# A change to a kernel

A Trainium2 kernel in raw Bass. Each change is traced through the code before it is run; then its result is given, and at the end why.

## The inputs

From the reference program:

~~~python
kernel_name = 'mk_seq_preln_d1_jaxref_r8_7ce3b1'
~~~

The reference program's inputs, by name, type and shape:

~~~text
L0_attn_x: float32 [4, 1024, 128]
L0_attn_Wqkv: float32 [128, 384]
L0_attn_Wout: float32 [128, 128]
L0_ffn_group_centroids: float32 [8, 128]
L0_ffn_expert_centroids: float32 [32, 128]
L0_ffn_bias: float32 [32]
L0_ffn_wg: float32 [32, 128, 256]
L0_ffn_wu: float32 [32, 128, 256]
L0_ffn_wd: float32 [32, 256, 128]
L0_ffn_sg: float32 [128, 256]
L0_ffn_su: float32 [128, 256]
L0_ffn_sd: float32 [256, 128]
~~~

## The kernel

This version passes the check below. Parts that the changes do not touch are left out, as marked.

~~~python
from collections import namedtuple
from contextlib import ExitStack
import concourse.bass as bass
from concourse import mybir
F32 = mybir.dt.float32
F32R = mybir.dt.float32r
BF16 = mybir.dt.bfloat16
U32 = mybir.dt.uint32
ALU = mybir.AluOpType
ACT = mybir.ActivationFunctionType
AX = mybir.AxisListType
P = 128
H, DH, WIN = 16, 8, 64
HALF = DH // 2
STRIP = 64
NS = P // STRIP
NG = H // NS
Q_HI, Q_MID, Q_LO = slice(0, 7, 3), slice(1, 5, 3), slice(2, 3)
K_HI, K_MID, K_LO = slice(0, 3), slice(3, 5), slice(6, 7)
PEN_ROW = 7 * DH
NU = H // 4
NEG = -1e30
NE, NGR, TOPG, TOPK = 32, 8, 4, 4
EPG = NE // NGR
FF = 256
EPS = 1e-5
Tile = namedtuple("Tile", "n half b")
def tile_of(half, b):
    return Tile(2 * half + b, half, b)
def constants(N, T):
# ... lines 31 to 46 left out
    fields = {
# ... lines 48 to 56 left out
        "numbers": np.tile(np.arange(NE), (P, 1)),
        "pair": ((np.arange(N // P)[None, :, None] * P + p[:, None, None]) * TOPK + np.arange(TOPK)).reshape(P, -1),
    }
    at, where = 0, {}
# ... lines 61 to 64 left out
def block_kernel(nc, x, w_qkv, w_out, group_c, expert_c, bias, w_g, w_u, w_d, s_g, s_u, s_d, const, out, where, cap):
    BT, T, D = x.shape
    N = BT * T
    NT = N // P
    NSLOT = NE * cap
    ST = cap // P
    SPAN = P + WIN
    ROW = D + 1
    OOB = float(1 << 20)
    QK_SCALE = float(DH) ** -0.5
    CH = cap // 2
    SHARED_EARLY = N // 1024
# ... lines 77 to 79 left out
    slots_d = nc.dram_tensor("expert_slots", [NSLOT, ROW], F32, kind="Internal").ap()
    pairs_d = nc.dram_tensor("pair_results", [N * TOPK, D], F32, kind="Internal").ap()
    slots_v = slots_d.rearrange("(e p j) c -> e p (j c)", p=P, j=ST)
    pairs_v = pairs_d.rearrange("(t p k) d -> t p (k d)", p=P, k=TOPK)
    with ExitStack() as ctx:
        def sb(name, shape, dt=F32):
            return ctx.enter_context(nc.sbuf_tensor(name, shape, dt))
        def sem(name):
            return ctx.enter_context(nc.semaphore(name))
        bank = [ctx.enter_context(nc.psum_tensor(f"bank{i}", [P, 512], F32)) for i in range(8)]
        x_all = sb("x_all", [P, NT, D])
# ... lines 91 to 93 left out
        def field(name):
            at, n = where[name]
            return cst[:, at:at + n]
# ... lines 97 to 109 left out
        comb_mv = sb("comb_mv", [P, 2, P], BF16)
# ... lines 111 to 113 left out
        centT = sb("centT", [P, NGR + NE])
# ... lines 115 to 121 left out
        pout = sb("pout", [P, 2, 3])
# ... lines 123 to 131 left out
        kT = sb("kT", [P, 2, NG, SPAN], BF16)
# ... lines 133 to 142 left out
        xfe = sb("xfe", [P, 2, TOPK, ROW])
        xfT = sb("xfT", [P, 2, P])
        sc = sb("sc", [P, NGR + NE])
# ... lines 146 to 170 left out
        wgu = sb("wgu", [P, 2, 2, FF])
        wdn = sb("wdn", [P, 2, 2, D])
        sact = sb("sact", [P, 2, 2, 512])
        fill = sb("fill", [P, ST, ROW])
        xg = sb("xg", [P, 2, ST, ROW])
        xgT = sb("xgT", [P, 2, cap])
        hact = sb("hact", [P, 2, 2, cap])
        yout = sb("yout", [P, 2, ST, D])
        ypair = sb("ypair", [P, 2, ST])
        yidx = sb("yidx", [P, 2, ST], U32)
        rload = sb("rload", [P, 4, TOPK, D])
        names = """const_loaded x_first x_loaded attn_w_loaded w_loaded cent_loaded fill_done zero_done filled zeroed
        cent_sum cent_len cent_unit centT_done centT_evac casts
        ln1 ln2 pow_done xn_ready xnT_done xnT_evac qkv_done rope_ab rope_r v_evac
        v_prev split_hi split_rest split_mid split_lo qkT_done qT_evac kT_evac k_prev p1_scores p1_reduced negm mT_done mT_evac
        p2_scores exp_done pv_done pv_evac pvT_done recip onorm oT_done oT_evac wout_done x1_ready xf_ready xfe_id
        xfT_done xfT_evac xfT_kept router_done sc_ready route gate_exp gate_done sel_ready acc_ready pos_done
        pos_read slots slot_ready sh_gu sh_act sh_mul sh_down sh_added
        xgT_done xgT_evac gu_done h_act h_mul down_done y_evac ypair_ready yidx_ready comb_step stored""".split()
        S = namedtuple("Semaphores", names)(*[sem(n) for n in names])
        dispatched = [sem(f"dispatched{b}") for b in range(2)]
        wgu_arrived = [sem(f"wgu_arrived{b}") for b in range(2)]
        wdn_arrived = [sem(f"wdn_arrived{b}") for b in range(2)]
        xg_arrived = [sem(f"xg_arrived{b}") for b in range(2)]
        y_sent = [sem(f"y_sent{b}") for b in range(2)]
        r_arrived = [sem(f"r_arrived{b}") for b in range(4)]
        def wait(eng, s, value):
            if not (isinstance(value, int) and value < 1):
                eng.wait_ge(s, value)
        def hold(eng):
            eng.nop(nofuse=True)
        def attention_steps(eng, step):
            FIRST = 6
            LAST = FIRST + (NT - 1 - FIRST) // 2 * 2
            def straight(tau):
                step(tau, *[tile_of((tau - k) // 2, (tau - k) % 2) if 0 <= tau - k < NT else None
                            for k in range(-1, 5)])
            for tau in range(-1, FIRST):
                straight(tau)
            with eng.Fori(0, (LAST - FIRST) // 2) as i:
                for c in range(2):
                    step(2 * i + (FIRST + c), *[tile_of(i + (FIRST + c - k) // 2, (FIRST + c - k) % 2)
                                                for k in range(-1, 5)])
            for tau in range(LAST, NT + 4):
                straight(tau)
        def lagged_steps(eng, step, count, ahead):
            FIRST = 3
            LAST = FIRST + (count - 1 - FIRST) // 2 * 2
            lags = range(-1 if ahead else 0, 2)
            def straight(n):
                step(*[tile_of((n - k) // 2, (n - k) % 2) if 0 <= n - k < count else None for k in lags])
# ... lines 222 to 228 left out
        def shared_steps(step, start, end):
            for m in range(start, end + 1):
                step(tile_of(m // 2, m % 2) if m < end else None,
                     tile_of((m - 1) // 2, (m - 1) % 2) if m > start else None)
        block = ctx.enter_context(nc.Block())
        @block.sync
        def _(sp):
            sp.dma_start(cst[:, :], const).then_inc(S.const_loaded, 16)
            sp.dma_start(x_all[:, 0:4, :], x_v[:, 0:4, :]).then_inc(S.x_first, 16)
            def load_wgu(e, c):
                sp.dma_start(wgu[:, c, 0], w_g[e]).then_inc(wgu_arrived[c], 16)
                sp.dma_start(wgu[:, c, 1], w_u[e]).then_inc(wgu_arrived[c], 16)
            def load_wdn(e, c):
                sp.dma_start(wdn[:, c], w_d[e].rearrange("(h p) n -> p h n", p=P)).then_inc(wdn_arrived[c], 16)
            def load_slots(e, c):
                sp.dma_start(xg[:, c].rearrange("p j c -> p (j c)"), slots_v[e]).then_inc(xg_arrived[c], 16)
# ... lines 245 to 278 left out
        def _(pool):
# ... lines 280 to 283 left out
            g.memset(rload[:, 0], 0.0).then_inc(S.zero_done, 1)
            pool.wait_ge(S.cent_sum, 1)
            pool.wait_ge(S.cent_len, 1)
            g.tensor_scalar(cent_n[:, 1:2], cent_n[:, 0:1], 1e-24, None, ALU.max).then_inc(S.cent_len, 1)
            pool.wait_ge(S.cent_len, 2)
            g.tensor_tensor(cent_n[:, 2:3], cent_n[:, 1:2], mhalf[0:NGR + NE, 0:1], ALU.pow).then_inc(S.cent_len, 1)
            def step(tau, tn, tf, tp, ts, tw, tr):
                if tf is not None:
                    b = tf.b
                    pool.wait_ge(S.rope_ab, 3 * tf.n + 3)
                    wait(pool, S.split_hi, 2 * (tf.n - 1))
                    wait(pool, S.split_rest, tf.n - 1)
                    g.tensor_tensor(rr[:, b], ra[:, :], rb[:, :], ALU.add).then_inc(S.rope_r, 1)
                if tr is not None:
                    pool.wait_ge(S.xfT_evac, tr.n + 1)
                    hold(pool)
                    g.tensor_copy(xfT_all[:, bass.ts(tr.n, P)], xfT[:, tr.b]).then_inc(S.xfT_kept, 1)
                if tw is not None or tn is not None:
                    lo, hi = (0 if tn is not None else 1), (3 if tw is not None else 1)
                    c = tn.b if tn is not None else tw.b
                    if tn is not None:
                        pool.wait_ge(S.ln1, 3 * tn.n + 3)
                    if tw is not None:
                        pool.wait_ge(S.ln2, 6 * tw.n + 6)
                    if isinstance(tau, int) and tau == -1:
                        pool.wait_ge(S.cent_len, 1)
                    g.tensor_tensor(pout[:, c, lo:hi], pin[:, c, lo:hi], mhalf[:, lo:hi], ALU.pow)\
                     .then_inc(S.pow_done, 1)
                if tf is not None:
                    pool.wait_ge(S.split_mid, 2 * tf.n + 2)
                    r = r1[:, :].rearrange("p (w h d) -> p w h d", w=2, h=H)
                    g.tensor_tensor(qk[:, tf.b, 0, :, 2, :], r[:, 0], qk[:, tf.b, 0, :, 4, :], ALU.subtract)\
                     .then_inc(S.split_lo, 1)
                    g.tensor_tensor(qk[:, tf.b, 1, :, 6, :], r[:, 1], qk[:, tf.b, 1, :, 4, :], ALU.subtract)\
                     .then_inc(S.split_lo, 1)
                if tw is not None:
                    wait(pool, dispatched[tw.b], 16 * TOPK * tw.half)
                    hold(pool)
                    g.tensor_copy(xfe[:, tw.b, :, D:ROW], pair[:, bass.ds(tw.n, 1), :].rearrange("p o k -> p k o"))\
                     .then_inc(S.xfe_id, 1)
                if tr is not None:
                    if isinstance(tr.n, int) and tr.n == 0:
                        pool.wait_ge(S.filled, 16 * NE)
                    pool.wait_ge(S.slot_ready, tr.n + 1)
                    pool.wait_ge(S.xfe_id, tr.n + 1)
                    pool.wait_ge(S.xf_ready, tr.n + 1)
                    hold(pool)
                    for k in range(TOPK):
                        g.indirect_dma_start(
                            out=slots_d, out_offset=bass.IndirectOffsetOnAxis(ap=sidx[:, tr.b, k:k + 1], axis=0),
                            in_=xfe[:, tr.b, k, :], in_offset=None, bounds_check=NSLOT - 1,
                            oob_is_err=False).then_inc(dispatched[tr.b], 16)
            attention_steps(pool, step)
            pool.wait_ge(S.zeroed, 16 * NT)
            with pool.Fori(0, NE // 2) as i:
                for c in range(2):
                    e = 2 * i + c
                    pool.wait_ge(S.yidx_ready, e + 1)
                    pool.wait_ge(S.y_evac, 2 * e + 2)
                    hold(pool)
                    for j in range(ST):
                        g.indirect_dma_start(
# ... lines 346 to 349 left out
        def _(act):
            a = nc.scalar
            act.dma_start(cent[0:NGR, :], group_c).then_inc(S.cent_loaded, 16)
            act.dma_start(cent[NGR:NGR + NE, :], expert_c).then_inc(S.cent_loaded, 16)
            act.dma_start(wqkv[:, :], w_qkv).then_inc(S.attn_w_loaded, 16)
            act.dma_start(wout[:, :], w_out).then_inc(S.attn_w_loaded, 16)
            act.dma_start(bias_b[:, :], bias.rearrange("(o e) -> o e", o=1).broadcast_to([P, NE]))\
               .then_inc(S.attn_w_loaded, 16)
            act.dma_start(x_all[:, 4:NT, :], x_v[:, 4:NT, :]).then_inc(S.x_loaded, 16)
            act.dma_start(sgw[:, :], s_g).then_inc(S.w_loaded, 16)
            act.dma_start(suw[:, :], s_u).then_inc(S.w_loaded, 16)
            act.dma_start(sdw[:, :, :], s_d.rearrange("(c p) n -> p c n", c=2)).then_inc(S.w_loaded, 16)
            act.wait_ge(S.cent_loaded, 32)
            a.activation(cent_sq[:, :], cent[:, :], ACT.Square, accum_out=cent_n[:, 0:1]).then_inc(S.cent_sum, 1)
            def step(tau, tn, tf, tp, ts, tw, tr):
                if tr is not None:
                    act.wait_ge(S.xfT_done, tr.n + 1)
                    wait(act, S.router_done, tr.n - 1)
                    wait(act, S.xfT_kept, tr.n - 1)
                    a.copy(xfT[:, tr.b], bank[4][:, 3 * D:3 * D + P]).then_inc(S.xfT_evac, 1)
                if tf is not None:
                    act.wait_ge(S.xnT_done, tf.n + 1)
                    wait(act, S.qkv_done, tf.n - 1)
                    a.copy(xnT[:, tf.b], bank[3][:, 2 * P:3 * P]).then_inc(S.xnT_evac, 1)
                if tw is not None:
                    act.wait_ge(S.oT_done, tw.n + 1)
                    wait(act, S.wout_done, tw.n - 1)
                    a.copy(oT[:, tw.b], bank[3][:, 0:P]).then_inc(S.oT_evac, 1)
                def high_parts(w):
                    if tf is not None:
                        act.wait_ge(S.rope_r, tf.n + 1)
                        wait(act, S.qkT_done, 2 * (tf.n - 1))
                        wait(act, S.split_lo, 2 * (tf.n - 1))
                        a.copy(qk[:, tf.b, w, :, (Q_HI, K_HI)[w], :],
                               rr[:, tf.b, w * D:(w + 1) * D].rearrange("p (h d) -> p h d", h=H)
                               .unsqueeze(2).broadcast_to([P, H, 3, DH])).then_inc(S.split_hi, 1)
                def exponentials(u):
                    if ts is not None:
                        wait(act, S.pv_done, ts.n - 1)
                        act.wait_ge(S.p2_scores, NU * ts.n + (u + 1))
                        a.activation(pt[:, ts.b, u], bank[2 + u % 2][:, :], ACT.Exp, scale=QK_SCALE)\
                         .then_inc(S.exp_done, 1)
                exponentials(0)
                high_parts(0)
                high_parts(1)
                exponentials(1)
                exponentials(2)
                exponentials(3)
                if tr is not None:
                    act.wait_ge(S.route, 12 * tr.n + 10)
                    wait(act, S.gate_done, 2 * (tr.n - 1))
                    a.activation(ex4[:, tr.b], ed4[:, tr.b], ACT.Exp, accum_out=exs[:, tr.b]).then_inc(S.gate_exp, 1)
                if ts is not None:
                    act.wait_ge(S.pv_done, ts.n + 1)
                    wait(act, S.pvT_done, ts.n - 1)
                    a.copy(pvT[:, ts.b], bank[7][:, :]).then_inc(S.pv_evac, 1)
                if tf is not None:
                    b = tf.b
                    v = bank[4][:, 2 * D:3 * D].rearrange("p (h d) -> p h d", h=H)
                    act.wait_ge(S.rope_ab, 3 * tf.n + 3)
                    wait(act, S.pv_done, tf.n - 1)
                    wait(act, S.v_prev, tf.n - 1)
                    a.copy(v_cur[:, b, :, 0:DH], v).then_inc(S.v_evac, 1)
                    a.copy(v_mix[WIN:P, b, :, 0:DH], v[0:WIN]).then_inc(S.v_evac, 1)
                    if not isinstance(tf.n, int) or tf.n:
                        act.wait_ge(S.v_evac, 2 * tf.n)
                        a.copy(v_mix[0:WIN, b, :, 0:DH], v_cur[WIN:P, 1 - b, :, 0:DH]).then_inc(S.v_prev, 1)
                    wait(act, S.p2_scores, NU * (tf.n - 1))
                    act.wait_ge(S.qkT_done, 2 * tf.n + 1)
                    a.copy(qT[:, b], bank[5][:, :].bitcast(BF16).rearrange("p (g t) -> p g t", g=NG))\
                     .then_inc(S.qT_evac, 1)
                    act.wait_ge(S.qkT_done, 2 * tf.n + 2)
                    wait(act, S.k_prev, tf.n - 1)
                    a.copy(kT[:, b, :, WIN:SPAN], bank[6][:, :].bitcast(BF16).rearrange("p (g t) -> p g t", g=NG))\
                     .then_inc(S.kT_evac, 1)
            attention_steps(act, step)
            def shared_step(m, _):
                if m is not None:
                    for h in range(2):
                        act.wait_ge(S.sh_gu, 4 * m.n + (2 * h + 1))
                        wait(act, S.sh_down, m.n - 1)
                        a.activation(sact[:, m.b, h], bank[h][:, :], ACT.Silu).then_inc(S.sh_act, 1)
            shared_steps(shared_step, 0, SHARED_EARLY)
            def expert_step(_, e, ed):
                def silu(ch):
                    for h in range(2):
                        act.wait_ge(S.gu_done, 8 * e.n + (4 * ch + 2 * h + 1))
                        a.activation(hact[:, e.b, h, ch * CH:(ch + 1) * CH], bank[2 + h][:, 0:CH], ACT.Silu)\
                         .then_inc(S.h_act, 1)
                if e is not None:
# ... lines 440 to 452 left out
            with act.Fori(0, NT // 2) as i:
                act.wait_ge(S.comb_step, 2 * TOPK * (i + 1))
                act.dma_start(out_v[:, bass.ds(2 * i, 2), :], x_all[:, bass.ds(2 * i, 2), :]).then_inc(S.stored, 16)
            act.wait_ge(S.stored, 16 * NT // 2)
        @block.tensor
        def _(pe):
# ... lines 459 to 465 left out
            def step(tau, tn, tf, tp, ts, tw, tr):
                def first_scores(u):
                    s, g4 = u % NS, u // NS * 4
                    bk = bank[u % 2]
                    wait(pe, S.p1_reduced, NU * tp.n + (u - 1) if not isinstance(tp.n, int) or tp.n else u - 1)
                    if u == 1:
                        wait(pe, S.mT_evac, tp.n)
                    mm(bk[:, :].rearrange("p (c j) -> p c j", c=4), ident_b[:, :],
                       maskq_b[:, :].unsqueeze(1).broadcast_to([P, 4, P]), start=True, stop=False,
# ... lines 475 to 483 left out
                def second_scores(u):
                    s, g4 = u % NS, u // NS * 4
                    bk = bank[2 + u % 2]
                    wait(pe, S.exp_done, NU * ts.n + (u - 1) if not isinstance(ts.n, int) or ts.n else u - 1)
                    for c in range(4):
                        mm(bk[:, c * P:(c + 1) * P], comb_st[0:WIN + 3 * H, NS * (g4 + c) + s, :],
                           comb_mv[0:WIN + 3 * H, ts.b, :], start=(c == 0), stop=False, skip_group_check=True)
                    rows = slice(STRIP * s, STRIP * (s + 1))
                    for c in range(4):
                        for hb in range(2):
                            at = c * P + hb * WIN
                            last = mm(bk[:, at:at + WIN], kT[rows, ts.b, g4 + c, hb * WIN:hb * WIN + P],
                                      qT[rows, ts.b, g4 + c, hb * WIN:(hb + 1) * WIN], start=False,
                                      stop=(c == 3 and hb == 1), skip_group_check=True)
                    last.then_inc(S.p2_scores, 1)
                def weighted_values(u):
                    pe.wait_ge(S.exp_done, NU * ts.n + (u + 1))
                    for c in range(4):
                        h = NS * (u // NS * 4 + c) + u % NS
                        for hb in range(2):
                            vals = (v_cur if hb else v_mix)[:, ts.b, h, :]
                            at = c * P + hb * WIN
                            to = h // 4 * P + hb * WIN
                            last = mm(bank[7][32 * (h % 4):32 * (h % 4 + 1), to:to + WIN], vals,
                                      pt[:, ts.b, u, at:at + WIN], start=True, stop=True)
                    return last
                if tr is not None:
                    pe.wait_ge(S.xf_ready, tr.n + 1)
                    pe.wait_ge(S.v_evac, min(2 * (tr.n + 4), 2 * NT) if isinstance(tr.n, int) else 2 * (tr.n + 4))
                    nc.tensor.transpose(bank[4][:, 3 * D:3 * D + P], xfe[:, tr.b, 0, 0:D], ident[:, :])\
                      .then_inc(S.xfT_done, 1)
                if tf is not None:
                    pe.wait_ge(S.xn_ready, tf.n + 1)
                    wait(pe, S.exp_done, NU * (tf.n - 2))
                    nc.tensor.transpose(bank[3][:, 2 * P:3 * P], xn[:, tf.b], ident[:, :]).then_inc(S.xnT_done, 1)
                if tw is not None:
                    pe.wait_ge(S.pv_evac, tw.n + 1)
                    pe.wait_ge(S.exp_done, NU * tw.n + NU)
                    for q in range(4):
                        last = nc.tensor.transpose(bank[2][:, q * P:(q + 1) * P], pvT[:, tw.b, q * P:(q + 1) * P],
                                                   ident[:, :])
                    last.then_inc(S.pvT_done, 1)
                if tr is not None:
                    pe.wait_ge(S.xfT_evac, tr.n + 1)
                    pe.wait_ge(S.kT_evac, min(tr.n + 4, NT) if isinstance(tr.n, int) else tr.n + 4)
                    wait(pe, S.pos_read, tr.n)
                    mm(bank[6][:, 0:NGR + NE], xfT[:, tr.b], centT[:, :], start=True, stop=True)\
                      .then_inc(S.router_done, 1)
                if tf is not None:
                    pe.wait_ge(S.xnT_evac, tf.n + 1)
                    wait(pe, S.v_evac, 2 * tf.n)
                    if tr is not None:
                        pe.wait_ge(S.xfT_evac, tr.n + 1)
                    mm(bank[4][:, 0:3 * D], xnT[:, tf.b], wqkv[:, :], start=True, stop=True).then_inc(S.qkv_done, 1)
                if tp is not None:
                    pe.wait_ge(S.qT_evac, tp.n + 1)
                    pe.wait_ge(S.kT_evac, tp.n + 1)
                    wait(pe, S.k_prev, tp.n)
                    first_scores(0)
                if tw is not None:
                    pe.wait_ge(S.onorm, tw.n + 1)
                    if tf is not None:
                        pe.wait_ge(S.xnT_evac, tf.n + 1)
                    nc.tensor.transpose(bank[3][:, 0:P], on[:, tw.b], ident[:, :]).then_inc(S.oT_done, 1)
                if tp is not None:
                    first_scores(1)
                if tw is not None:
                    pe.wait_ge(S.oT_evac, tw.n + 1)
                    mm(bank[3][:, P:2 * P], oT[:, tw.b], wout[:, :], start=True, stop=True).then_inc(S.wout_done, 1)
                if tp is not None:
                    first_scores(2)
                if ts is not None:
                    pe.wait_ge(S.mT_evac, ts.n + 1)
                    wait(pe, S.onorm, ts.n)
                    second_scores(0)
                if tp is not None:
                    first_scores(3)
                if ts is not None:
                    wait(pe, S.x1_ready, ts.n)
                    if tf is not None:
                        pe.wait_ge(S.xnT_evac, tf.n + 1)
                    second_scores(1)
                    second_scores(2)
                    second_scores(3)
                if tr is not None:
                    pe.wait_ge(S.sel_ready, tr.n + 1)
                    wait(pe, S.acc_ready, tr.n)
                    pe.wait_ge(S.sc_ready, tr.n + 1)
                    mm(bank[6][:, P:P + NE], before_b[:, :], msel[:, tr.b], start=True, stop=False)
                    mm(bank[6][:, P:P + NE], ones_b[:, :], macc[:, tr.b], start=False, stop=True)\
                      .then_inc(S.pos_done, 1)
                if ts is not None:
                    pe.wait_ge(S.v_evac, 2 * ts.n + 2)
                    wait(pe, S.v_prev, ts.n)
                    wait(pe, S.pv_evac, ts.n)
                    for u in range(NU):
                        last = weighted_values(u)
                    last.then_inc(S.pv_done, 1)
                if tp is not None:
                    pe.wait_ge(S.p1_reduced, NU * tp.n + NU)
                    pe.wait_ge(S.negm, 4 * tp.n + 4)
                    hold(pe)
                    nc.tensor.transpose(bank[1][:, :].bitcast(BF16)[0:3 * H, 0:P],
                                        mp[:, tp.b].rearrange("p c h -> p (c h)"), ident_b[:, :])\
                      .then_inc(S.mT_done, 1)
                if tf is not None:
                    pe.wait_ge(S.split_hi, 2 * tf.n + 2)
                    pe.wait_ge(S.split_lo, 2 * tf.n + 2)
                    wait(pe, S.qT_evac, tf.n)
                    for w in range(2):
                        if w and tr is not None:
                            pe.wait_ge(S.pos_read, tr.n + 1)
                        for gg in range(NG):
                            last = nc.tensor.transpose(
                                bank[5 + w][:, :].bitcast(BF16)[:, gg * P:(gg + 1) * P],
                                qk[:, tf.b, w, NS * gg:NS * (gg + 1)].rearrange("p h c d -> p (h c d)"),
                                ident_b[:, :])
                        last.then_inc(S.qkT_done, 1)
            attention_steps(pe, step)
            pe.wait_ge(S.w_loaded, 16 * 3)
            pe.wait_ge(S.mT_evac, NT)
            pe.wait_ge(S.v_evac, 2 * NT)
            pe.wait_ge(S.pos_read, NT)
            pe.wait_ge(S.xfT_kept, NT)
            pe.wait_ge(S.x1_ready, NT)
            def shared_step(m, md):
                if m is not None:
                    for h in range(2):
                        cols = slice(h * P, (h + 1) * P)
                        wait(pe, S.sh_act, 2 * m.n + (h - 1) if not isinstance(m.n, int) or m.n else 0)
                        mm(bank[h][:, :], sgw[:, cols], xfT_all[:, bass.ts(m.n, 512)], start=True, stop=True)\
                          .then_inc(S.sh_gu, 1)
                        wait(pe, S.sh_mul, 2 * m.n + (h - 1) if not isinstance(m.n, int) or m.n else 0)
                        mm(bank[2 + h][:, :], suw[:, cols], xfT_all[:, bass.ts(m.n, 512)], start=True, stop=True)\
                          .then_inc(S.sh_gu, 1)
                if md is not None:
                    pe.wait_ge(S.sh_mul, 2 * md.n + 2)
                    wait(pe, S.sh_added, md.n - 1)
                    for j in range(4):
                        for h in range(2):
                            last = mm(bank[4 + md.b][:, j * D:(j + 1) * D], sact[:, md.b, h, j * P:(j + 1) * P],
                                      sdw[:, h, :], start=(h == 0), stop=(h == 1))
                    last.then_inc(S.sh_down, 1)
            shared_steps(shared_step, 0, SHARED_EARLY)
            pe.wait_ge(S.sh_added, SHARED_EARLY)
            def expert_step(en, e, ed):
                def gate_up(ch):
                    for h in range(2):
                        for w in range(2):
                            wait(pe, (S.h_act, S.h_mul)[w],
                                 4 * e.n + (2 * ch + h - 1) if not isinstance(e.n, int) or e.n else 2 * ch + h - 1)
                            mm(bank[2 + 2 * w + h][:, 0:CH], wgu[:, e.b, w, h * P:(h + 1) * P],
                               xgT[:, e.b, ch * CH:(ch + 1) * CH], start=True, stop=True).then_inc(S.gu_done, 1)
                if e is not None:
                    pe.wait_ge(wgu_arrived[e.b], 32 * (e.half + 1))
# ... lines 639 to 665 left out
        def _(dve):
# ... lines 667 to 683 left out
                v.tensor_copy(before_b[:, :], field("before")),
# ... lines 685 to 693 left out
            dve.wait_ge(S.cent_len, 3)
            v.tensor_scalar(cent_sq[:, :], cent[:, :], cent_n[:, 2:3], None, ALU.mult).then_inc(S.cent_unit, 1)
            dve.wait_ge(S.centT_done, 1)
            v.tensor_copy(centT[:, :], bank[0][:, 0:NGR + NE]).then_inc(S.centT_evac, 1)
            dve.wait_ge(S.x_first, 16)
            dve.wait_ge(S.attn_w_loaded, 16 * 3)
            def step(tau, tn, tf, tp, ts, tw, tr):
                def maxima(u):
                    m = mx[:, tp.b].rearrange("p (g s) -> p g s", s=NS)
                    s, g4 = u % NS, u // NS * 4
                    dve.wait_ge(S.p1_scores, NU * tp.n + (u + 1))
                    v.tensor_reduce(m[:, g4:g4 + 4, s], bank[u % 2][:, :].rearrange("p (c j) -> p c j", c=4),
                                    AX.X, ALU.max).then_inc(S.p1_reduced, 1)
                R = 12
# ... lines 708 to 710 left out
                def weight_sums():
                    dve.wait_ge(S.pvT_done, tw.n + 1)
                    wait(dve, S.onorm, tw.n)
                    v.reciprocal(rec[:, :], pv[:, :, DH]).then_inc(S.recip, 1)
                def over_sums():
                    dve.wait_ge(S.recip, tw.n + 1)
                    wait(dve, S.oT_done, tw.n - 1)
                    v.tensor_tensor(on[:, tw.b].rearrange("p (h d) -> p h d", h=H), pv[:, :, 0:DH],
                                    rec[:, :].unsqueeze(2).broadcast_to([P, H, DH]), ALU.mult).then_inc(S.onorm, 1)
                def add_attention():
                    dve.wait_ge(S.wout_done, tw.n + 1)
                    v.tensor_tensor(row(tw), row(tw), bank[3][:, P:2 * P], ALU.add).then_inc(S.x1_ready, 1)
                def second_stats():
                    dve.wait_ge(S.x1_ready, tw.n + 1)
                    hold(dve)
                    v.bn_stats(st2[:, :], row(tw)).then_inc(S.ln2, 1)
                def second_mean():
                    dve.wait_ge(S.ln2, 6 * tw.n + 1)
                    hold(dve)
                    v.bn_aggr(mv2[:, tw.b], st2[:, :]).then_inc(S.ln2, 1)
                def second_var():
                    dve.wait_ge(S.ln2, 6 * tw.n + 2)
                    v.tensor_scalar(pin[:, tw.b, 1:2], mv2[:, tw.b, 1:2], EPS, None, ALU.add).then_inc(S.ln2, 1)
                def length_a():
                    dve.wait_ge(S.ln2, 6 * tw.n + 3)
                    v.reciprocal(ve[:, 0:1], pin[:, tw.b, 1:2]).then_inc(S.ln2, 1)
                def length_b():
                    dve.wait_ge(S.ln2, 6 * tw.n + 4)
                    v.tensor_scalar(ve[:, 1:2], ve[:, 0:1], mv2[:, tw.b, 1:2], float(D), ALU.mult, ALU.mult)\
                     .then_inc(S.ln2, 1)
                def length_c():
                    dve.wait_ge(S.ln2, 6 * tw.n + 5)
                    v.tensor_scalar(pin[:, tw.b, 2:3], ve[:, 1:2], 1e-24, None, ALU.max).then_inc(S.ln2, 1)
                def second_norm():
                    dve.wait_ge(S.pow_done, tau + 2)
                    wait(dve, dispatched[tw.b], 16 * TOPK * tw.half)
                    wait(dve, S.xfT_done, tw.n - 1)
                    v.tensor_scalar(xfe[:, tw.b, :, 0:D], x_all[:, bass.ds(tw.n, 1), :].broadcast_to([P, TOPK, D]),
                                    mv2[:, tw.b, 0:1], pout[:, tw.b, 1:2], ALU.subtract, ALU.mult)\
                     .then_inc(S.xf_ready, 1)
                def first_stats():
                    if isinstance(tn.n, int) and tn.n == 4:
                        dve.wait_ge(S.x_loaded, 16)
                    v.bn_stats(st1[:, :], row(tn)).then_inc(S.ln1, 1)
                def first_mean():
                    dve.wait_ge(S.ln1, 3 * tn.n + 1)
                    hold(dve)
                    v.bn_aggr(mv1[:, tn.b], st1[:, :]).then_inc(S.ln1, 1)
                def first_var():
                    dve.wait_ge(S.ln1, 3 * tn.n + 2)
                    v.tensor_scalar(pin[:, tn.b, 0:1], mv1[:, tn.b, 1:2], EPS, None, ALU.add).then_inc(S.ln1, 1)
                def first_norm():
                    dve.wait_ge(S.pow_done, tau + 2)
                    wait(dve, S.xnT_done, tn.n - 1)
                    v.tensor_scalar(xn[:, tn.b], row(tn), mv1[:, tn.b, 0:1], pout[:, tn.b, 0:1], ALU.subtract,
                                    ALU.mult).then_inc(S.xn_ready, 1)
                def rotate(part):
                    z = bank[4][:, 0:2 * D].rearrange("p (h c i) -> p h c i", c=2, i=HALF)
# ... lines 769 to 771 left out
                    if part == 0:
                        dve.wait_ge(S.qkv_done, tf.n + 1)
                        wait(dve, S.rope_r, tf.n)
                        v.tensor_tensor(ra[:, :].rearrange("p (m i) -> p m i", i=HALF),
                                        bank[4][:, 0:2 * D].rearrange("p (m i) -> p m i", i=HALF), ct,
                                        ALU.mult).then_inc(S.rope_ab, 1)
                    elif part == 1:
                        v.scalar_tensor_tensor(zb[:, :, 0], z[:, :, 1], -1.0, stn, ALU.mult, ALU.mult)\
                         .then_inc(S.rope_ab, 1)
                    else:
                        v.tensor_tensor(zb[:, :, 1], z[:, :, 0], stn, ALU.mult).then_inc(S.rope_ab, 1)
                def rest():
                    dve.wait_ge(S.split_hi, 2 * tf.n + 2)
                    wait(dve, S.split_lo, 2 * tf.n)
                    v.tensor_tensor(r1[:, :].rearrange("p (m d) -> p m d", d=DH),
                                    rr[:, tf.b].rearrange("p (m d) -> p m d", d=DH),
                                    qk[:, tf.b, :, :, 0, :].rearrange("p w h d -> p (w h) d"), ALU.subtract)\
                     .then_inc(S.split_rest, 1)
                def middle(w):
                    dve.wait_ge(S.split_rest, tf.n + 1)
                    src = r1[:, w * D:(w + 1) * D].rearrange("p (h d) -> p h d", h=H)
                    v.tensor_copy(qk[:, tf.b, w, :, (Q_MID, K_MID)[w], :],
                                  src.unsqueeze(2).broadcast_to([P, H, 2, DH])).then_inc(S.split_mid, 1)
                def earlier_keys():
                    if not isinstance(tf.n, int) or tf.n:
                        dve.wait_ge(S.kT_evac, tf.n)
                        wait(dve, S.p2_scores, NU * (tf.n - 1))
                        v.tensor_scalar(kT[:, tf.b, :, 0:WIN], kT[:, 1 - tf.b, :, P:SPAN],
                                        pen[:, bass.ds(tf.n, 1)], None, ALU.add).then_inc(S.k_prev, 1)
                def maxima(u):
                    m = mx[:, tp.b].rearrange("p (g s) -> p g s", s=NS)
                    s, g4 = u % NS, u // NS * 4
                    dve.wait_ge(S.p1_scores, NU * tp.n + (u + 1))
                    v.tensor_reduce(m[:, g4:g4 + 4, s], bank[u % 2][:, :].rearrange("p (c j) -> p c j", c=4),
                                    AX.X, ALU.max).then_inc(S.p1_reduced, 1)
                def minus_hi():
                    dve.wait_ge(S.p1_reduced, NU * tp.n + NU)
                    wait(dve, S.mT_done, tp.n - 1)
                    v.tensor_scalar(mp[:, tp.b, 0], mx[:, tp.b], -1.0, None, ALU.mult).then_inc(S.negm, 1)
                def minus_rest():
                    dve.wait_ge(S.negm, 4 * tp.n + 1)
                    v.scalar_tensor_tensor(nm[:, :], mx[:, tp.b], -1.0, mp[:, tp.b, 0], ALU.mult,
                                           ALU.subtract).then_inc(S.negm, 1)
                def minus_mid():
                    dve.wait_ge(S.negm, 4 * tp.n + 2)
                    v.tensor_copy(mp[:, tp.b, 1], nm[:, :]).then_inc(S.negm, 1)
                def minus_lo():
                    dve.wait_ge(S.negm, 4 * tp.n + 3)
                    v.tensor_tensor(mp[:, tp.b, 2], nm[:, :], mp[:, tp.b, 1], ALU.subtract).then_inc(S.negm, 1)
                def maxima_rows():
                    dve.wait_ge(S.mT_done, tp.n + 1)
                    wait(dve, S.p2_scores, NU * (tp.n - 1))
                    v.tensor_copy(comb_mv[WIN:WIN + 3 * H, tp.b, :], bank[1][:, :].bitcast(BF16)[0:3 * H, 0:P])\
                     .then_inc(S.mT_evac, 1)
                def scores():
                    dve.wait_ge(S.router_done, tr.n + 1)
                    v.tensor_scalar(sc[:, :], bank[6][:, 0:NGR + NE], pout[:, tr.b, 2:3], None, ALU.mult)\
                     .then_inc(S.sc_ready, 1)
                def groups_a():
                    dve.wait_ge(S.sc_ready, tr.n + 1)
                    v.tensor_tensor(es[:, :], sc[:, NGR:NGR + NE], bias_b[:, :], ALU.add).then_inc(S.route, 1)
                    v.max(gm8[:, :], sc[:, 0:NGR]).then_inc(S.route, 1)
                def groups_b():
                    dve.wait_ge(S.route, R * tr.n + 2)
                    hold(dve)
                    v.max_index(gi8[:, :], gm8[:, :], sc[:, 0:NGR]).then_inc(S.route, 1)
                def groups_c():
                    dve.wait_ge(S.route, R * tr.n + 3)
                    v.tensor_tensor(geq[:, :, :], numbers[:, 0:NGR].unsqueeze(2).broadcast_to([P, NGR, TOPG]),
                                    gi8[:, 0:TOPG].unsqueeze(1).broadcast_to([P, NGR, TOPG]), ALU.is_equal)\
                     .then_inc(S.route, 1)
                def groups_d():
                    dve.wait_ge(S.route, R * tr.n + 4)
                    v.tensor_reduce(gsel[:, :], geq[:, :, :], AX.X, ALU.add).then_inc(S.route, 1)
                def masked_a():
                    dve.wait_ge(S.route, R * tr.n + 5)
                    v.tensor_scalar(gpen[:, :], gsel[:, :], 1e9, -1e9, ALU.mult, ALU.add).then_inc(S.route, 1)
                    v.tensor_tensor(by_group(es2[:, :]), by_group(es[:, :]),
                                    gsel[:, :].unsqueeze(2).broadcast_to([P, NGR, EPG]), ALU.mult)\
                     .then_inc(S.route, 1)
                def masked_b():
                    dve.wait_ge(S.route, R * tr.n + 7)
                    v.tensor_tensor(by_group(es[:, :]), by_group(es2[:, :]),
                                    gpen[:, :].unsqueeze(2).broadcast_to([P, NGR, EPG]), ALU.add)\
                     .then_inc(S.route, 1)
                def experts_a():
                    dve.wait_ge(S.route, R * tr.n + 8)
                    hold(dve)
                    v.max(em8[:, :], es[:, :]).then_inc(S.route, 1)
                def experts_b():
                    dve.wait_ge(S.route, R * tr.n + 9)
                    wait(dve, S.gate_exp, tr.n - 1)
                    hold(dve)
                    v.tensor_scalar(ed4[:, tr.b], em8[:, 0:TOPK], em8[:, 0:1], None, ALU.subtract)\
                     .then_inc(S.route, 1)
                    v.max_index(ei8[:, :], em8[:, :], es[:, :]).then_inc(S.route, 1)
                def marks_a():
                    dve.wait_ge(S.route, R * tr.n + 11)
                    v.tensor_tensor(oh[:, :, :], numbers.unsqueeze(1).broadcast_to([P, TOPK, NE]),
                                    ei8[:, 0:TOPK].unsqueeze(2).broadcast_to([P, TOPK, NE]), ALU.is_equal)\
                     .then_inc(S.route, 1)
                def marks_b():
                    dve.wait_ge(S.route, R * tr.n + 12)
                    wait(dve, S.pos_done, tr.n - 1)
                    with nc.allow_low_precision("marks are 0 or 1"):
                        v.tensor_reduce(msel[:, tr.b], oh[:, :, :].rearrange("p k e -> p e k"), AX.X, ALU.add)\
                         .then_inc(S.sel_ready, 1)
                def totals():
                    dve.wait_ge(S.pos_done, tr.n + 1)
                    v.tensor_tensor(macc[:, 1 - tr.b], macc[:, tr.b], msel[:, tr.b], ALU.add).then_inc(S.acc_ready, 1)
                def positions_a():
                    dve.wait_ge(S.pos_done, tr.n + 1)
                    v.tensor_tensor(ohp[:, :, :], oh[:, :, :],
                                    bank[6][:, P:P + NE].unsqueeze(1).broadcast_to([P, TOPK, NE]), ALU.mult)\
                     .then_inc(S.pos_read, 1)
                def positions_b():
                    dve.wait_ge(S.pos_read, tr.n + 1)
                    v.tensor_reduce(posk[:, :], ohp[:, :, :], AX.X, ALU.add).then_inc(S.slots, 1)
                def slots_a():
                    dve.wait_ge(S.slots, 4 * tr.n + 1)
                    v.tensor_scalar(keep[:, :], posk[:, :], float(cap), None, ALU.is_lt).then_inc(S.slots, 1)
                    v.scalar_tensor_tensor(slotf[:, :], ei8[:, 0:TOPK], float(cap), posk[:, :], ALU.mult,
                                           ALU.add).then_inc(S.slots, 1)
                def slots_b():
                    dve.wait_ge(S.slots, 4 * tr.n + 3)
                    v.scalar_tensor_tensor(slotf2[:, :], keep[:, :], -OOB, slotf[:, :], ALU.mult, ALU.add)\
                     .then_inc(S.slots, 1)
                def slots_c():
                    dve.wait_ge(S.slots, 4 * tr.n + 4)
                    wait(dve, dispatched[tr.b], 16 * TOPK * tr.half)
                    v.tensor_scalar(sidx[:, tr.b], slotf2[:, :], OOB, None, ALU.add).then_inc(S.slot_ready, 1)
                def gates_a():
                    dve.wait_ge(S.gate_exp, tr.n + 1)
                    v.reciprocal(exr[:, :], exs[:, tr.b]).then_inc(S.gate_done, 1)
                def gates_b():
                    dve.wait_ge(S.gate_done, 2 * tr.n + 1)
                    v.scalar_tensor_tensor(gates[:, bass.ds(tr.n, 1), :].rearrange("p o k -> p (o k)"), ex4[:, tr.b],
                                           exr[:, :], keep[:, :], ALU.mult, ALU.mult).then_inc(S.gate_done, 1)
                def at(tile, operation, *args):
                    if tile is not None:
                        operation(*args)
# ... lines 913 to 943 left out
                at(tf, middle, 1)
                at(tp, maxima, 3)
                at(tr, positions_a)
                at(tp, minus_hi)
                at(tr, positions_b)
                at(tp, minus_rest)
                at(tr, totals)
                at(tr, slots_a)
                at(tp, minus_mid)
                at(tr, slots_b)
                at(tp, minus_lo)
                at(tn, first_norm)
                at(tw, second_norm)
                at(tr, slots_c)
                at(tr, gates_a)
                at(tp, maxima_rows)
                at(tr, gates_b)
                at(tf, earlier_keys)
            attention_steps(dve, step)
            def shared_step(m, md):
                if m is not None:
                    for h in range(2):
                        dve.wait_ge(S.sh_act, 2 * m.n + (h + 1))
                        dve.wait_ge(S.sh_gu, 4 * m.n + (2 * h + 2))
                        v.tensor_tensor(sact[:, m.b, h], sact[:, m.b, h], bank[2 + h][:, :], ALU.mult)\
                         .then_inc(S.sh_mul, 1)
                if md is not None:
                    dve.wait_ge(S.sh_down, md.n + 1)
                    xs = x_all[:, bass.ds(4 * md.n, 4), :]
                    v.tensor_tensor(xs, xs, bank[4 + md.b][:, :].rearrange("p (t d) -> p t d", d=D), ALU.add)\
                     .then_inc(S.sh_added, 1)
            shared_steps(shared_step, 0, SHARED_EARLY)
            def expert_step(en, e, ed):
                def times_up(ch):
                    for h in range(2):
                        dve.wait_ge(S.h_act, 4 * e.n + (2 * ch + h + 1))
                        dve.wait_ge(S.gu_done, 8 * e.n + (4 * ch + 2 * h + 2))
                        hs = hact[:, e.b, h, ch * CH:(ch + 1) * CH]
                        v.tensor_tensor(hs, hs, bank[4 + h][:, 0:CH], ALU.mult).then_inc(S.h_mul, 1)
                if e is not None:
                    times_up(0)
# ... lines 985 to 1015 left out
_INS = ["L0_attn_x", "L0_attn_Wqkv", "L0_attn_Wout", "L0_ffn_group_centroids", "L0_ffn_expert_centroids",
        "L0_ffn_bias", "L0_ffn_wg", "L0_ffn_wu", "L0_ffn_wd", "L0_ffn_sg", "L0_ffn_su", "L0_ffn_sd"]
def kernel(**inputs):
# ... lines 1019 to 1024 left out
    for name in _INS:
        a = _np.ascontiguousarray(inputs[name])
        arrays[f"in_{name}_dram"] = a
        args.append(nc.dram_tensor(f"in_{name}_dram", a.shape, _mybir.dt.from_np(a.dtype), kind="ExternalInput").ap())
# ... lines 1029 to 1031 left out
    args.append(nc.dram_tensor("constants_dram", const.shape, _mybir.dt.float32, kind="ExternalInput").ap())
    args.append(nc.dram_tensor("out_0_dram", shape, _mybir.dt.float32, kind="ExternalOutput").ap())
# ... lines 1034 to 1037 left out
~~~

## The check

Each version is built for the chip and then run in the instruction-level simulator with its race detector on. The run must end, and the outputs must be finite and agree with the reference within bounds. A version can fail by a data race, a semaphore race, a deadlock, NaN or inf, wrong values, a read of memory that it has not written, or a refusal by the build. The simulator fills memory that was never written with NaN and refuses most reads of bytes that still belong to an earlier tile.

## Change 1, to the kernel above

~~~diff
--- before.py
+++ after.py
@@ -183,7 +183,7 @@
         cent_sum cent_len cent_unit centT_done centT_evac casts
         ln1 ln2 pow_done xn_ready xnT_done xnT_evac qkv_done rope_ab rope_r v_evac
         v_prev split_hi split_rest split_mid split_lo qkT_done qT_evac kT_evac k_prev p1_scores p1_reduced negm mT_done mT_evac
-        p2_scores exp_done pv_done pv_evac pvT_done recip onorm oT_done oT_evac wout_done x1_ready xf_ready xfe_id
+        p2_scores exp_done pv_done pv_evac pvT_done recip onorm oT_done oT_evac wout_done x1_ready xf_ready xf_copied xfe_id
         xfT_done xfT_evac xfT_kept router_done sc_ready route gate_exp gate_done sel_ready acc_ready pos_done
         pos_read slots slot_ready sh_gu sh_act sh_mul sh_down sh_added
         xgT_done xgT_evac gu_done h_act h_mul down_done y_evac ypair_ready yidx_ready comb_step stored""".split()
@@ -327,6 +327,7 @@
                     pool.wait_ge(S.slot_ready, tr.n + 1)
                     pool.wait_ge(S.xfe_id, tr.n + 1)
                     pool.wait_ge(S.xf_ready, tr.n + 1)
+                    pool.wait_ge(S.xf_copied, tr.n + 1)
                     hold(pool)
                     for k in range(TOPK):
                         g.indirect_dma_start(
@@ -371,6 +372,16 @@
                     act.wait_ge(S.xnT_done, tf.n + 1)
                     wait(act, S.qkv_done, tf.n - 1)
                     a.copy(xnT[:, tf.b], bank[3][:, 2 * P:3 * P]).then_inc(S.xnT_evac, 1)
+                if tp is not None:
+                    act.wait_ge(S.qkT_done, 2 * tp.n + 2)
+                    wait(act, S.k_prev, tp.n - 1)
+                    wait(act, S.p2_scores, NU * (tp.n - 1))
+                    a.copy(kT[:, tp.b, :, WIN:SPAN], bank[6][:, :].bitcast(BF16).rearrange("p (g t) -> p g t", g=NG))\
+                     .then_inc(S.kT_evac, 1)
+                if tr is not None:
+                    act.wait_ge(S.xf_ready, tr.n + 1)
+                    a.copy(xfe[:, tr.b, 1:TOPK, 0:D], xfe[:, tr.b, 0:1, 0:D].broadcast_to([P, TOPK - 1, D]))\
+                     .then_inc(S.xf_copied, 1)
                 if tw is not None:
                     act.wait_ge(S.oT_done, tw.n + 1)
                     wait(act, S.wout_done, tw.n - 1)
@@ -403,6 +414,11 @@
                     act.wait_ge(S.pv_done, ts.n + 1)
                     wait(act, S.pvT_done, ts.n - 1)
                     a.copy(pvT[:, ts.b], bank[7][:, :]).then_inc(S.pv_evac, 1)
+                if tp is not None:
+                    act.wait_ge(S.mT_done, tp.n + 1)
+                    wait(act, S.p2_scores, NU * (tp.n - 1))
+                    a.copy(comb_mv[WIN:WIN + 3 * H, tp.b, :], bank[1][:, :].bitcast(BF16)[0:3 * H, 0:P])\
+                     .then_inc(S.mT_evac, 1)
                 if tf is not None:
                     b = tf.b
                     v = bank[4][:, 2 * D:3 * D].rearrange("p (h d) -> p h d", h=H)
@@ -418,10 +434,6 @@
                     act.wait_ge(S.qkT_done, 2 * tf.n + 1)
                     a.copy(qT[:, b], bank[5][:, :].bitcast(BF16).rearrange("p (g t) -> p g t", g=NG))\
                      .then_inc(S.qT_evac, 1)
-                    act.wait_ge(S.qkT_done, 2 * tf.n + 2)
-                    wait(act, S.k_prev, tf.n - 1)
-                    a.copy(kT[:, b, :, WIN:SPAN], bank[6][:, :].bitcast(BF16).rearrange("p (g t) -> p g t", g=NG))\
-                     .then_inc(S.kT_evac, 1)
             attention_steps(act, step)
             def shared_step(m, _):
                 if m is not None:
@@ -525,9 +537,9 @@
                     last.then_inc(S.pvT_done, 1)
                 if tr is not None:
                     pe.wait_ge(S.xfT_evac, tr.n + 1)
-                    pe.wait_ge(S.kT_evac, min(tr.n + 4, NT) if isinstance(tr.n, int) else tr.n + 4)
-                    wait(pe, S.pos_read, tr.n)
-                    mm(bank[6][:, 0:NGR + NE], xfT[:, tr.b], centT[:, :], start=True, stop=True)\
+                    pe.wait_ge(S.exp_done, min(NU * (tr.n + 2), NU * NT) if isinstance(tr.n, int)
+                               else NU * (tr.n + 2))
+                    mm(bank[3][:, 3 * P:3 * P + NGR + NE], xfT[:, tr.b], centT[:, :], start=True, stop=True)\
                       .then_inc(S.router_done, 1)
                 if tf is not None:
                     pe.wait_ge(S.xnT_evac, tf.n + 1)
@@ -562,13 +574,16 @@
                     wait(pe, S.x1_ready, ts.n)
                     if tf is not None:
                         pe.wait_ge(S.xnT_evac, tf.n + 1)
+                    if tr is not None:
+                        pe.wait_ge(S.sc_ready, tr.n + 1)
                     second_scores(1)
                     second_scores(2)
                     second_scores(3)
                 if tr is not None:
                     pe.wait_ge(S.sel_ready, tr.n + 1)
                     wait(pe, S.acc_ready, tr.n)
-                    pe.wait_ge(S.sc_ready, tr.n + 1)
+                    pe.wait_ge(S.kT_evac, min(tr.n + 4, NT) if isinstance(tr.n, int) else tr.n + 4)
+                    wait(pe, S.pos_read, tr.n)
                     mm(bank[6][:, P:P + NE], before_b[:, :], msel[:, tr.b], start=True, stop=False)
                     mm(bank[6][:, P:P + NE], ones_b[:, :], macc[:, tr.b], start=False, stop=True)\
                       .then_inc(S.pos_done, 1)
@@ -745,7 +760,7 @@
                     dve.wait_ge(S.pow_done, tau + 2)
                     wait(dve, dispatched[tw.b], 16 * TOPK * tw.half)
                     wait(dve, S.xfT_done, tw.n - 1)
-                    v.tensor_scalar(xfe[:, tw.b, :, 0:D], x_all[:, bass.ds(tw.n, 1), :].broadcast_to([P, TOPK, D]),
+                    v.tensor_scalar(xfe[:, tw.b, 0, 0:D], row(tw),
                                     mv2[:, tw.b, 0:1], pout[:, tw.b, 1:2], ALU.subtract, ALU.mult)\
                      .then_inc(S.xf_ready, 1)
                 def first_stats():
@@ -818,14 +833,9 @@
                 def minus_lo():
                     dve.wait_ge(S.negm, 4 * tp.n + 3)
                     v.tensor_tensor(mp[:, tp.b, 2], nm[:, :], mp[:, tp.b, 1], ALU.subtract).then_inc(S.negm, 1)
-                def maxima_rows():
-                    dve.wait_ge(S.mT_done, tp.n + 1)
-                    wait(dve, S.p2_scores, NU * (tp.n - 1))
-                    v.tensor_copy(comb_mv[WIN:WIN + 3 * H, tp.b, :], bank[1][:, :].bitcast(BF16)[0:3 * H, 0:P])\
-                     .then_inc(S.mT_evac, 1)
                 def scores():
                     dve.wait_ge(S.router_done, tr.n + 1)
-                    v.tensor_scalar(sc[:, :], bank[6][:, 0:NGR + NE], pout[:, tr.b, 2:3], None, ALU.mult)\
+                    v.tensor_scalar(sc[:, :], bank[3][:, 3 * P:3 * P + NGR + NE], pout[:, tr.b, 2:3], None, ALU.mult)\
                      .then_inc(S.sc_ready, 1)
                 def groups_a():
                     dve.wait_ge(S.sc_ready, tr.n + 1)
@@ -956,7 +966,6 @@
                 at(tw, second_norm)
                 at(tr, slots_c)
                 at(tr, gates_a)
-                at(tp, maxima_rows)
                 at(tr, gates_b)
                 at(tf, earlier_keys)
             attention_steps(dve, step)
~~~

### Trace

1. The diff, hunk by hunk.
- Names: a semaphore `xf_copied` is added.
- Pool: the dispatch of `tr` also waits `S.xf_copied >= tr.n + 1`.
- ACT, early in the step: the `kT` copy (bank 6 to SBUF) moves from tile `tf` to tile `tp`. A new copy fills `xfe[:, b, 1:TOPK, 0:D]` from row 0.
- ACT, after `pv_evac`: the `comb_mv` copy out of bank 1 arrives, incrementing `mT_evac`. The old `kT` copy goes.
- PE router: its output moves from bank 6 to bank 3, columns 3P to 3P+40. The `kT_evac` and `pos_read` waits become an `exp_done` wait.
- PE: a `sc_ready` wait goes before `second_scores(1)`. The `pos` matmul gets the `kT_evac` and `pos_read` waits.
- DVE: `second_norm` writes row 0 of `xfe` only, `maxima_rows` goes, and `scores` reads bank 3.

2. Roles. `step` receives tiles for k from -1 to 4, so at `tau` tn=tau+1, tf=tau, tp=tau-1, ts=tau-2, tw=tau-3, tr=tau-4. At tau=4: tf=4, tp=3, ts=2, tw=1, tr=0. At tau=10: 10, 9, 8, 7, 6. At the last step, NT+3, only tr=NT-1 remains.

3. `kT` one step later: can it overwrite live keys? At tau=10 ACT writes tile 9 into slot 1, which held tile 7. The reader `earlier_keys` of tile 8 counts 8 in `k_prev`, since tile 0 adds none, and the wait is tp.n-1 = 8. The scores of tile 7 are covered by `wait(act, S.p2_scores, NU * (tp.n - 1))`, that is NU*8, tiles 0 to 7. First scores precede those on PE. This closes.

4. Does anyone now read `kT` or reuse bank 6 too soon? PE has `pe.wait_ge(S.kT_evac, tp.n + 1)` before `first_scores(0)`. `earlier_keys` of tile 10 waits `kT_evac` >= 10, met by the copy of tile 9 in the same ACT step. The transposes of tile 10 into bank 6 come after PE's wait for 10. The `pos` matmul waits tr.n+4 = 10, or NT at the tail, and `positions_a` is closed by `pos_read`. Bank 6 holds.

5. Can the new ACT order lock up? At tau=10 the `kT` copy needs `qkT_done` 20 and `p2_scores` NU*8, both from PE step 9, and `k_prev` 8 from DVE step 8. The `xfe` copy needs `xf_ready` 7, from `second_norm` of tile 6 in DVE step 9. The `mT` copy needs `mT_done` 10; PE reaches that transpose after `p1_reduced` and `negm`, which do not depend on ACT's later work. No cycle appears in the printed lines.

6. `xfe` rows 1 to 3: who fills them before the scatter? ACT does, and Pool waits `xf_copied` before the indirect DMA. Could the copy overwrite a slot still being sent? `second_norm` waits `dispatched[tw.b]` before it raises `xf_ready`, on which ACT waits. The next `second_norm` on that slot waits for the DMAs, which follow the copy. Pool's own write is to column D alone. Closed.

7. `comb_mv` on ACT: the source is PSUM partitions 0 to 47 in BF16, the destination SBUF partitions 64 to 111. The PSUM page lets ScalarE read PSUM at any dtype, and the output is SBUF. The old contents are closed by `p2_scores`, and bank 1's reuse by `wait(pe, S.mT_evac, tp.n)`.

8. Router into bank 3: are the old scores gone? At tau=10 `exp_done` must reach NU*8, covering tiles 0 to 7; tile 7 was `ts` in step 9. At the tail the `min` caps it at NU*NT. The exponentials' reads are therefore ordered.

9. Bank 3 has another reader in this very step. PE issues `nc.tensor.transpose(bank[3][:, 2 * P:3 * P], xn[:, tf.b], ident[:, :])` with `xnT_done`, and ACT answers `a.copy(xnT[:, tf.b], bank[3][:, 2 * P:3 * P])` with `xnT_evac`. What orders that read against the router's write? Before `mm(bank[3][:, 3 * P:3 * P + NGR + NE], ...)` PE waits:
- `xfT_evac` tr.n+1: ACT's `xfT` copy, which stands before the `xnT` copy in ACT's step.
- `exp_done` NU*(tr.n+2): ACT work of step tau-1.
- `pv_evac` tw.n+1 and `exp_done` NU*tw.n+NU, for the `pvT` transposes: also step tau-1.

`pe.wait_ge(S.xnT_evac, tf.n + 1)` comes only afterwards, in the `tf` block of the QKV matmul.

10. At tau=4 (tr=0, tf=4) this gives: the transpose raises `xnT_done` to 5; ACT raises `xfT_evac` to 1 and starts the `xnT` copy; PE with `xfT_evac`=1 and `exp_done`=2*NU may write bank 3 while ACT reads it. The columns are disjoint, 256 to 383 against 384 to 423, but the partitions are all 128. The Trainium skill's "PSUM — Partial Sum Buffer" says that two engines on one bank and quadrant collide even at disjoint columns, and asks for guarding by bank. The code around keeps that rule: ACT waits `rope_ab` before reading V from bank 4 beside DVE's read of other columns, and PE waits `xnT_evac` before `oT` goes into bank 3 at columns 0 to 127.

11. Second look at bank 3: DVE `scores` now reads it. The `oT` transpose and the `wout` matmul write it after waiting `onorm`, `xnT_evac` and `oT_evac`; the `sc_ready` wait stands only before `second_scores(1)`. Whether `onorm` implies `scores` finished depends on the DVE order in the lines left out, so this stays undecided. Step 9 does not need it.

12. Weighing. The SBUF hand-offs, bank 1 and bank 6 hold, and no cycle was found. The router's write and ACT's `xnT` read of bank 3 are unordered in every step with both `tr` and `tf`, from tau=4 on. The waits leave that open whatever the timing, and values would probably survive in the columns, so the expected first failure is the race detector reporting a PSUM bank conflict.

Verdict before the run: it fails with a data race (chance of passing: 6 in 100).

### Result

The version failed with a data race.

~~~text
PsumBankConflict: PSUM bank conflict (core 0): PE WRITE(bank3) and the earlier Activation READ(bank3) both use PSUM bank 3, partitions 0-31, and nothing orders them: the earlier instruction is Activation instruction #56 and engine PE is only synchronized with Activation instructions through #55.
Prior Instruction I-815 : ACT TensorCopy wait:S[qkv_done]>=3 out=[dt.float32@xnT_set:[[256, 128], [1, 128]]] in=[dt.float32@bank3_set+256:[[512, 128], [1, 128]]]  update:S[xnT_evac]++1
Current Instruction I-1951 :  PE Matmult wait:S[exp_done]>=8 out=[dt.float32@bank3_set+384:[[512, 128], [1, 40]]] in=[dt.float32@centT_set:[[40, 128], [1, 40]], dt.float32@xfT_set:[[256, 128], [1, 128]]] start_tensor_calc=True stop_tensor_calc=True tile_size=(128, 128) tile_position=(0, 0)  update:S[router_done]++1
~~~

## Trying a fix

Steps 9 and 10: PE `I-1951` (`exp_done>=8`) writes bank 3 while synchronized with Activation through #55, short of #56, `I-815`, the `xnT` read. Repair: `xnT_evac` before the router matmul; for step 11's neighbouring gap, `sc_ready` before the `oT` transpose.

~~~diff
--- before.py
+++ after.py
@@ -540,4 +540,6 @@
                     pe.wait_ge(S.exp_done, min(NU * (tr.n + 2), NU * NT) if isinstance(tr.n, int)
                                else NU * (tr.n + 2))
+                    if tf is not None:
+                        pe.wait_ge(S.xnT_evac, tf.n + 1)
                     mm(bank[3][:, 3 * P:3 * P + NGR + NE], xfT[:, tr.b], centT[:, :], start=True, stop=True)\
                       .then_inc(S.router_done, 1)
@@ -557,4 +559,6 @@
                     if tf is not None:
                         pe.wait_ge(S.xnT_evac, tf.n + 1)
+                    if tr is not None:
+                        pe.wait_ge(S.sc_ready, tr.n + 1)
                     nc.tensor.transpose(bank[3][:, 0:P], on[:, tw.b], ident[:, :]).then_inc(S.oT_done, 1)
                 if tp is not None:
~~~

The `xnT` copy needs only the transpose that PE has already issued and the earlier `qkv_done`, so the first wait closes the conflict without a cycle. The `sc_ready` wait orders the DVE read before `oT`. It could lock up if the left-out DVE order puts `scores` behind `maxima(1)` or `add_attention`; without the wait that order would conflict on bank 3 anyway. A pass is likely. Chance of passing: 86 in 100.

The patched version passed the check.

The run confirms that the two waits together clear the simulator's check, though the patched version was not run on a chip. The first cures the fault by ordering the router `mm` after the `xnT` copy. The second rests on left-out DVE order, and no run shows whether it was needed. The try's "that order would conflict on bank 3 anyway" is false for `scores` behind `add_attention`: `add_attention` waits `wout_done`, so that read would come after the `oT` and `wout` writes, and `sc_ready` would hold back `second_scores(1)`. In that order the added wait would have locked up a correct order; the pass shows that it does not arise. "needs only the transpose" is false: ACT's `xfT` copy also precedes, already awaited by `xfT_evac`.

## Why change 1 failed

The rule that decides is in the Trainium skill's "PSUM — Partial Sum Buffer": two engines may not use one bank and quadrant unordered, even at disjoint columns. In the passing kernel the router wrote bank 6, which ACT's `xnT` copy does not touch. A chip would be harmed if the accesses overlap: that page measured PSUM_COLLISION errors and wrong reads for TensorE writes against ScalarE reads.

The trace in hindsight. Step 9 decided it, by finding `xnT_evac` only after the router write. Its list leaves out two more waits on ACT, `v_evac` at 2*(tr.n+4) and `exp_done` at NU*(tf.n-2), but both are met by ACT's step tau-1 and do not cover the read. Step 12's "values would probably survive in the columns" is untested in the simulator, because the run stopped at the conflict, and it would be false for a chip: the PSUM page measured that colliding readers mostly get wrong data and that disjoint columns collide too. Step 11 rested on the left-out DVE order and remains unsettled for the failing version. The patched version does not have that doubt, because `sc_ready` precedes the `oT` transpose there; its pass also shows that this wait closes no cycle. The failing run settles nothing about the `kT`, `xfe` and `comb_mv` moves; the patched version keeps them and passed.

To carry over. When a matmul output moves to another PSUM bank, list every other engine's access to that bank in the same quadrants, disjoint columns and neighbouring steps included. Check that each one is ordered before or after the new write, and before or after the read of the new output.
